# A change to a kernel

A Trainium2 kernel in raw Bass. Each change is traced through the code before it is run; then its result is given, and at the end why.

## The inputs

From the reference program:

~~~python
kernel_name = 'mk_xattn_ffn_d1_seqx_r8_90b915'
~~~

The reference program's inputs, by name, type and shape:

~~~text
x: float32 [2, 512, 128]
ctx_1024: float32 [2, 77, 128]
L0_xattn_Wq: float32 [128, 128]
L0_xattn_bq: float32 [128]
L0_xattn_Wk: float32 [128, 128]
L0_xattn_bk: float32 [128]
L0_xattn_Wv: float32 [128, 128]
L0_xattn_bv: float32 [128]
L0_xattn_Wo: float32 [128, 128]
L0_xattn_bo: float32 [128]
L0_ffn_switch_w: float32 [128, 8]
L0_ffn_switch_b: float32 [8]
L0_ffn_w1: float32 [8, 128, 512]
L0_ffn_b1: float32 [8, 512]
L0_ffn_w2: float32 [8, 512, 128]
L0_ffn_b2: float32 [8, 128]
~~~

## The kernel

This version passes the check below. Parts that the changes do not touch are left out, as marked.

~~~python
from contextlib import ExitStack
import numpy as np
import concourse.bass as bass
from concourse import mybir
P = 128
B, S, D = 2, 512, 128
SK = 77
H, DH = 16, 8
E, F = 8, 512
NTOK = B * S
C = NTOK // P
CB = S // P
G = 4
GD = D // G
HG = H // G
KT = 3
KR = -(-HG * SK // KT)
KC = KT * KR
FC = F // P
NX = C - 1
NT = E + NX
W1, W2 = 0, F
WB = 2 * F
WCOLS = 2 * F + FC
MEAN, RSTD, PROB, TOK = D, D + 1, D + 2, D + 3
ROW = D + 4
EPS = 1e-5
DIRECT = 4
AHEAD = 2
LEAD = 3
KW, KB, QB, IDENT = 0, D, D + G, D + G + 1
KMASK = IDENT + P
KSIGN = KMASK + HG
CTX = KSIGN + 1
NFIRST = CTX + B * SK
QW, VW, OW, RW = 0, D, 2 * D, 3 * D
NSECOND = 3 * D + E
VMASK = 0
DESC = VMASK + KT * P
TRI = DESC + E
JUMP = TRI + E * E
BASE = JUMP + E
TILE_NO = BASE + E
NCONST = TILE_NO + NX
TILES_PER = (1 - 2.0 ** -12) / P
ROUND = 1.5 * 2.0 ** 23
def first_constants():
    p = np.arange(P)
    t = np.zeros((P, P + HG + 1), np.float32)
    t[:, 0:P] = np.eye(P)
    for h in range(HG):
        t[:, P + h] = (p % GD) // DH == h
    t[:, P + HG] = -((p // GD) % 2)
    return t
def constants():
    t = np.zeros((P, NCONST), np.float32)
# ... lines 57 to 63 left out
    t[:, DESC:DESC + E] = E - e
    t[:, TRI:TRI + E * E] = P * (e[None, :] < e[:, None]).reshape(-1)
    t[:, JUMP:JUMP + E] = (E - 1) * P - P * e
    t[:, BASE:BASE + E] = P * e
    t[:, TILE_NO:TILE_NO + NX] = P * np.arange(NX)
    return t
def build_program(nc, x, w_first, w_second, rows_1, const, weights, b2, out):
    F32, F32R, BF16, I32 = mybir.dt.float32, mybir.dt.float32r, mybir.dt.bfloat16, mybir.dt.int32
    ALU, ACT, AX = mybir.AluOpType, mybir.ActivationFunctionType, mybir.AxisListType.X
    ctx = ExitStack()
    with ctx:
        def sb(name, shape, dt=F32):
            return ctx.enter_context(nc.sbuf_tensor(name, shape, dt))
        def sem(name):
            return ctx.enter_context(nc.semaphore(name))
# ... lines 79 to 96 left out
        rstd1 = sb("rstd1", [P, C])
        xn = sb("xn", [P, C, D])
        xnT = sb("xnT", [P, B, S])
        q_part = sb("q_part", [P, B, 2, S], F32R)
        q_stack = sb("q_stack", [P, B, G, S], F32R)
        kf = sb("kf", [P, G, B * SK])
# ... lines 103 to 119 left out
        before = sb("before", [P, E, E])
# ... lines 121 to 127 left out
        late = sb("late", [P, CB, E])
        slotf = sb("slotf", [P, C])
        slot = sb("slot", [P, C], I32)
        slot_no = sb("slot_no", [P, DIRECT * P])
        slot_no_i = sb("slot_no_i", [P, DIRECT * P], I32)
        shift2 = sb("shift2", [P, C])
        upto = sb("upto", [1, B, E])
        cmp_t = sb("cmp_t", [1, B, NX, E])
        owner_f = sb("owner_f", [1, B, NX])
        owner_s = sb("owner_s", [1, NX])
        owner = sb("owner", [1, NX], I32)
        blank = sb("blank", [P, ROW])
        shared = sb("shared", [P, B * KT * G * S])
        probs = shared[0:KR, :].rearrange("p (b t g s) -> p b t g s", b=B, t=KT, g=G)
        srow, sxn, sxnT, y_sb, o_sb = (
            shared[:, NT * at:NT * (at + n)].rearrange("p (i n) -> p i n", i=NT)
            for at, n in ((0, ROW), (ROW, D), (ROW + D, P), (ROW + D + P, D), (ROW + 2 * D + P, D)))
        hT = shared[:, NT * (ROW + 3 * D + P):NT * (ROW + 3 * D + P) + 3 * F].rearrange("p (i n) -> p i n", i=3)
        x1n, x1_part = xn, q_part
        one_hot = q_stack[:].rearrange("p b g s -> p (b g) s")
        w_sb = sb("w_sb", [P, NT, WCOLS])
        b2_sb = sb("b2_sb", [P, NT, D])
        pair = [ctx.enter_context(nc.psum_tensor(f"pair{i}", [P, 2, 512], F32)) for i in range(2)]
        bank = [ctx.enter_context(nc.psum_tensor(f"bank{i}", [P, 512], F32)) for i in range(4)]
        k_ps, v_ps = pair
        xT_ps = [bank[0], bank[1]]
        q_ps = bank[2]
        stack_ps = [bank[0], bank[3]]
        att_ps = [bank[1], bank[2]]
        y_ps = [[bank[0][:, c * D:(c + 1) * D] for c in range(CB)],
                [t[:, 0:D] for t in (bank[3], bank[1], pair[0][:, 0, :], pair[0][:, 1, :])]]
        x1T_ps = [[bank[3][:, c * P:(c + 1) * P] for c in range(CB)],
                  [t[:, 0:P] for t in (pair[1][:, 0, :], pair[1][:, 1, :], bank[3], bank[1])]]
        logit_ps = [bank[1], bank[2]]
        rank_bank = [bank[0], pair[0][:, 0, :]]
        rank_ps = [t[:, 0:CB * E].rearrange("p (c e) -> p c e", c=CB) for t in rank_bank]
        count_ps = [t[:, CB * E:CB * E + E] for t in rank_bank]
        mean_ps = pair[1][:, 1, KT * P:KT * P + E]
        h_ps = [pair[1][:, 0, :], pair[1][:, 1, :]]
        direct_ps = bank[0]
        t_ps = [bank[0], bank[1]]
        f_ps = [bank[2], bank[3]]
        slots_dram = nc.dram_tensor("slots_dram", (NT * P, ROW), F32).ap()
        x_in = [sem(f"x_in{b}") for b in range(B)]
        first_in, second_in, cst_in, brow_in = sem("first_in"), sem("second_in"), sem("cst_in"), sem("brow_in")
        w_in, b2_in = sem("w_in"), sem("b2_in")
        wx_in = [sem(f"wx_in{i}") for i in range(NX)]
        slot_no_ok, shift2_ok, x1n_ok, x1_high_ok = sem("slot_no_ok"), sem("shift2_ok"), sem("x1n_ok"), sem("x1_high_ok")
        x1_low_ok, one_hot_ok, direct_ok, direct_copied = (sem("x1_low_ok"), sem("one_hot_ok"), sem("direct_ok"),
                                                           sem("direct_copied"))
        blank_ok, blanked, stored = sem("blank_ok"), sem("blanked"), sem("stored")
        sent = [sem("sent"), sem("sent_last")]
# ... lines 180 to 193 left out
        score_ok, prob_ok, att_ok, att_copied = sem("score_ok"), sem("prob_ok"), sem("att_ok"), sem("att_copied")
        y_ok, x1_ok, aggr2_ok, rstd2_ok = sem("y_ok"), sem("x1_ok"), sem("aggr2_ok"), sem("rstd2_ok")
        x1T_ok, x1T_copied, logit_ok, logit_read = sem("x1T_ok"), sem("x1T_copied"), sem("logit_ok"), sem("logit_read")
        lsub_ok, sig_ok, chosen_ok, rank_ok, rank_read = (sem("lsub_ok"), sem("sig_ok"), sem("chosen_ok"),
                                                          sem("rank_ok"), sem("rank_read"))
        slot_ok, owner_ok, prob_row_ok = sem("slot_ok"), sem("owner_ok"), sem("prob_row_ok")
        sxn_ok, sT_ok, sT_copied, h_ok, gelu_ok, f_ok, f_read, o_ok = (
            sem("sxn_ok"), sem("sT_ok"), sem("sT_copied"), sem("h_ok"), sem("gelu_ok"), sem("f_ok"),
            sem("f_read"), sem("o_ok"))
        units = [(0, t, pr) for pr in range(2) for t in range(KT)] + [(1, t, pr) for t in range(KT) for pr in range(2)]
        ATT_AFTER = {(b, t): 1 + max(n for n, u in enumerate(units) if u[:2] == (b, t)) for b in range(B) for t in range(KT)}
        ACT_STACKS = (0, 2)
        srow_parts = [(DIRECT, DIRECT + 3), (0, DIRECT), (DIRECT + 3, NT)]
        block = ctx.enter_context(nc.Block())
        @block.sync
        def _(sp):
            xv = x.rearrange("(c p) d -> p c d", p=P)
            sp.dma_start(x_sb[:, 0:CB, :], xv[:, 0:CB, :]).then_inc(x_in[0], 16)
            sp.dma_start(w2nd[:], w_second).then_inc(second_in, 16)
            sp.dma_start(x_sb[:, CB:C, :], xv[:, CB:C, :]).then_inc(x_in[1], 16)
            sp.dma_start(cst[:], const).then_inc(cst_in, 16)
            sp.dma_start(brow[:], rows_1.to_broadcast([P, 2 * D + E])).then_inc(brow_in, 16)
            sp.wait_ge(blank_ok, 2)
            sp.dma_start(slots_dram.rearrange("(n p) r -> p n r", p=P), blank[:].unsqueeze(1).to_broadcast([P, NT, ROW])
                         ).then_inc(blanked, 16)
            for e in range(0, E, 2):
                sp.dma_start(w_sb[:, e:e + 2, :], weights[e:e + 2].rearrange("e p n -> p e n")).then_inc(w_in, 16)
            sp.dma_start(b2_sb[:, 0:E, :], b2.rearrange("e d -> (e d)").unsqueeze(0).to_broadcast([P, E * D])
                         .rearrange("p (e d) -> p e d", e=E)).then_inc(b2_in, 16)
            sp.wait_ge(sent[0], 16 * (CB + 1))
            sp.wait_ge(sent[1], 16 * (CB - 1))
            for i, (a, z) in enumerate(srow_parts):
                sp.dma_start(srow[:, a:z, :], slots_dram[a * P:z * P, :].rearrange("(n p) r -> p n r", p=P)
                             ).then_inc(srow_in[i], 16)
            sp.wait_ge(owner_ok, 1)
            for i in range(NX):
                e = sp.value_load(owner[0:1, i:i + 1], min_val=0, max_val=E - 1)
                sp.dma_start(w_sb[:, E + i, :], weights[bass.ds(e, 1)].rearrange("e p n -> p (e n)")).then_inc(wx_in[i], 16)
                sp.dma_start(b2_sb[:, E + i, :], b2[bass.ds(e, 1)].to_broadcast([P, D])).then_inc(wx_in[i], 16)
        @block.gpsimd
        def _(pool):
            gp = nc.gpsimd
            gp.memset(heat[:], -0.5).then_inc(heat_ok, 1)
            gp.memset(half[:], -0.5).then_inc(half_ok, 1)
            gp.memset(ctxrep[:, :, HG * SK:KC], 0.0).then_inc(ctxrep_ok, 1)
            gp.memset(sel[:].bitcast(F32), 0.0).then_inc(sel_zero, 1)
            gp.memset(blank[:], 0.0).then_inc(blank_ok, 1)
            pool.wait_ge(blank_ok, 1)
            gp.memset(blank[:, TOK:TOK + 1].bitcast(I32), NTOK).then_inc(blank_ok, 1)
            gp.iota(rows[:, :, TOK:TOK + 1].bitcast(I32).rearrange("p c o -> p (c o)"), pattern=[[P, C]], base=0,
                    channel_multiplier=1).then_inc(tok_ok, 1)
            gp.memset(mean_w[:], 1.0 / D).then_inc(ones_ok, 1)
            gp.memset(kblk[:, :, :, HG * SK:KC].bitcast(F32), 0.0).then_inc(kblk_ok, 1)
            gp.memset(tri_bf[:], 1.0).then_inc(tri_ok, 1)
            for b in range(B):
                cs = slice(b * CB, (b + 1) * CB)
                pool.wait_ge(aggr_ok, b + 1)
                gp.tensor_scalar(var_eps[:, cs], ln1[:, cs, 1], EPS, None, ALU.add).then_inc(pool_step, 1)
                pool.wait_ge(pool_step, b + 1)
                if b == 0:
                    pool.wait_ge(half_ok, 1)
                gp.tensor_tensor(rstd1[:, cs], var_eps[:, cs], half[:, cs], ALU.pow).then_inc(rstd_ok, 1)
            pool.wait_ge(tri_ok, 1)
            gp.affine_select(out=tri_bf[:, 0:P], in_=tri_bf[:, 0:P], compare_op=ALU.is_gt, fill=0.0, base=0,
                             pattern=[[1, P]], channel_multiplier=-1).then_inc(tri_ok, 1)
            pool.wait_ge(brow_in, 16)
            pool.wait_ge(cst_in, 16)
            gp.tensor_tensor(bvm[:], cst[0:KR, VMASK:VMASK + KT * P].rearrange("p (t n) -> p t n", t=KT),
                             brow[0:KR, 0:D].unsqueeze(1).to_broadcast([KR, KT, P]), ALU.mult).then_inc(bvm_ok, 1)
            for b in range(B):
                cs = slice(b * CB, (b + 1) * CB)
                pool.wait_ge(xn_ok, (b + 1) * CB)
                gp.tensor_tensor(x_sb[:, cs, :], x_sb[:, cs, :], brow[:, D:2 * D].unsqueeze(1).to_broadcast([P, CB, D]),
                                 ALU.add).then_inc(xb_ok, 1)
            gp.iota(slot_no_i[:], pattern=[[1, DIRECT * P]], base=0, channel_multiplier=0).then_inc(slot_no_ok, 1)
            pool.wait_ge(slot_no_ok, 1)
            gp.tensor_copy(slot_no[:], slot_no_i[:]).then_inc(slot_no_ok, 1)
            for n in range(C // 2):
                cs = slice(2 * n, 2 * n + 2)
                pool.wait_ge(aggr2_ok, n + 1)
                gp.tensor_scalar(var_eps[:, cs], rows[:, cs, RSTD], EPS, None, ALU.add).then_inc(pool_step, 1)
                pool.wait_ge(pool_step, B + n + 1)
                gp.tensor_tensor(rows[:, cs, RSTD], var_eps[:, cs], half[:, cs], ALU.pow).then_inc(rstd2_ok, 1)
            pool.wait_ge(blanked, 16)
            pool.wait_ge(tok_ok, 1)
            for b in range(B):
                pool.wait_ge(rstd2_ok, (b + 1) * CB // 2)
                pool.wait_ge(prob_row_ok, b + 1)
                pool.wait_ge(slot_ok, b + 1)
                for c in range(b * CB, (b + 1) * CB):
                    gp.indirect_dma_start(slots_dram, bass.IndirectOffsetOnAxis(ap=slot[:, c:c + 1], axis=0),
                                          rows[:, c, :], None, bounds_check=NT * P - 1, oob_is_err=False
                                          ).then_inc(sent[c > CB], 16)
            for i in range(NT):
                pool.wait_ge(o_ok, i + 1)
                gp.indirect_dma_start(out, bass.IndirectOffsetOnAxis(ap=srow[:, i, TOK:TOK + 1].bitcast(I32), axis=0),
                                      o_sb[:, i, :], None, bounds_check=NTOK - 1, oob_is_err=False).then_inc(stored, 16)
            pool.wait_ge(stored, 16 * NT)
        @block.vector
        def _(dve):
            v = nc.vector
            steps = [0]
            def note(ins):
                steps[0] += 1
                ins.then_inc(dve_step, 1)
                return steps[0]
            def need(step):
                dve.wait_ge(dve_step, step)
            def done(ins):
                need(note(ins))
            def normalise_first(b):
                dve.wait_ge(rstd_ok, b + 1)
                for c in range(b * CB, (b + 1) * CB):
                    v.tensor_scalar(xn[:, c, :], x_sb[:, c, :], ln1[:, c, 0:1], rstd1[:, c:c + 1],
                                    ALU.subtract, ALU.mult).then_inc(xn_ok, 1)
            def moments(b):
                dve.wait_ge(x_in[b], 16)
                for c in range(b * CB, (b + 1) * CB):
                    ins = v.bn_stats(stats[:, c, :], x_sb[:, c, :])
                done(ins)
                for c in range(b * CB, (b + 1) * CB):
                    ins = v.bn_aggr(ln1[:, c, :], stats[:, c, :])
                ins.then_inc(aggr_ok, 1)
            def split_low(b):
                dve.wait_ge(qhi_ok, b + 1)
                v.scalar_tensor_tensor(q_part[:, b, 1, :], q_ps[:], w1st[:, QB:QB + 1], q_part[:, b, 0, :].bitcast(F32),
                                       ALU.add, ALU.subtract).then_inc(qlo_ok, 1)
            def copy_stack(n):
                dve.wait_ge(stack_ok, n + 1)
                v.tensor_copy(q_stack[:, n // G, n % G, :], stack_ps[n % 2][:]).then_inc(stacked[n % 2], 1)
# ... lines 324 to 342 left out
            def mask_keys(b):
                dve.wait_ge(kpart_ok, 1)
                for h in range(HG):
                    v.tensor_scalar(kblk[:, b, :, h * SK:(h + 1) * SK], kb[:, b], w1st[:, KMASK + h:KMASK + h + 1], None,
                                    ALU.mult).then_inc(kblk_ok, 1)
# ... lines 348 to 354 left out
            copy_stack(1)
            v.tensor_tensor(rw_c[:], w2nd[:, RW:RW + E], mean_ps, ALU.subtract).then_inc(rw_ok, 1)
            normalise_first(1)
            def add_value_bias(b):
                dve.wait_ge(v_read, B)
                dve.wait_ge(bvm_ok, 1)
                v.tensor_tensor(vblk[:, b].rearrange("p t n -> p (t n)"), vtmp[:, b, :],
                                bvm[:].rearrange("p t n -> p (t n)"), ALU.add).then_inc(vblk_ok, 1)
# ... lines 363 to 372 left out
            def add_residual(n):
                dve.wait_ge(y_ok, CB)
                dve.wait_ge(xb_ok, 1)
                v.tensor_tensor(rows[:, n, 0:D], y_ps[0][n], x_sb[:, n, :], ALU.add).then_inc(x1_ok, 1)
            def x1_stats(n):
                dve.wait_ge(x1_ok, n + 1)
                return v.bn_stats(stats[:, n, :], rows[:, n, 0:D])
            def x1_moments(n):
                for m in (n, n + 1):
                    ins = v.bn_aggr(rows[:, m, MEAN:RSTD + 1], stats[:, m, :])
                ins.then_inc(aggr2_ok, 1)
            bc = [P, CB, E]
            rows_of = [slice(b * CB, (b + 1) * CB) for b in range(B)]
            def choose(b):
                cs = rows_of[b]
                dve.wait_ge(logit_ok, CB * (b + 1))
                dve.wait_ge(rstd2_ok, (b + 1) * CB // 2)
                v.tensor_tensor(logit[:, cs, :], logit_ps[b][:, 0:CB * E].rearrange("p (c e) -> p c e", c=CB),
                                rows[:, cs, RSTD:RSTD + 1].to_broadcast(bc), ALU.mult).then_inc(logit_read, 1)
                dve.wait_ge(logit_read, b + 1)
                done(v.tensor_tensor(logit[:, cs, :], logit[:, cs, :],
                                     brow[:, 2 * D:2 * D + E].unsqueeze(1).to_broadcast(bc), ALU.add))
                done(v.tensor_reduce(lmax[:, cs], logit[:, cs, :], AX, ALU.max))
                big = lmax[:, cs].unsqueeze(2).to_broadcast(bc)
                store_shift(b)
                is_big = note(v.tensor_tensor(eq[:, cs, :], logit[:, cs, :], big, ALU.is_equal))
                v.tensor_tensor(lsub[:, cs, :], logit[:, cs, :], big, ALU.subtract).then_inc(lsub_ok, 1)
                need(is_big)
                done(v.tensor_tensor(eq[:, cs, :], eq[:, cs, :], cst[:, DESC:DESC + E].unsqueeze(1).to_broadcast(bc), ALU.mult))
                done(v.tensor_reduce(first[:, cs], eq[:, cs, :], AX, ALU.max))
                v.tensor_tensor(chosen[:, cs, :], eq[:, cs, :], first[:, cs].unsqueeze(2).to_broadcast(bc),
                                ALU.is_equal).then_inc(chosen_ok, 1)
            def prob_reciprocal(b):
                dve.wait_ge(sig_ok, 2 * (b + 1))
                return note(v.reciprocal(lexp[:, rows_of[b], :], sig[:, 1, rows_of[b], :]))
            def prob_exp(b):
                cs = rows_of[b]
                return note(v.tensor_tensor(lexp[:, cs, :], lexp[:, cs, :], sig[:, 0, cs, :], ALU.mult))
            def prob_sum(b):
                return note(v.tensor_reduce(lsum[:, rows_of[b]], lexp[:, rows_of[b], :], AX, ALU.add))
            def prob_store(b):
                v.reciprocal(rows[:, rows_of[b], PROB], lsum[:, rows_of[b]]).then_inc(prob_row_ok, 1)
            def tiles_before(b):
                return note(v.scalar_tensor_tensor(
                    before[:], rounded[:, b, :].unsqueeze(1).to_broadcast([P, E, E]), ROUND,
                    cst[:, TRI:TRI + E * E].rearrange("p (e f) -> p e f", e=E), ALU.subtract, ALU.mult))
            def sum_before(b):
                return note(v.tensor_reduce(opened[:, b, :], before[:], AX, ALU.add))
            def in_slots(b):
                return note(v.tensor_scalar(extra[:, b, :], rounded[:, b, :], ROUND, float(P), ALU.subtract, ALU.mult))
            def store_slots(b, s8):
                with nc.allow_low_precision(reason="slot numbers are whole and small"):
                    v.tensor_reduce(slot[:, rows_of[b]], s8, AX, ALU.add).then_inc(slot_ok, 1)
                return note(v.tensor_reduce(slotf[:, rows_of[b]], s8, AX, ALU.add))
            def store_shift(b):
                cs = rows_of[b]
                v.scalar_tensor_tensor(shift2[:, cs], rows[:, cs, MEAN], -1.0, rows[:, cs, RSTD], ALU.mult, ALU.mult
                                       ).then_inc(shift2_ok, 1)
            def low_part(b):
                dve.wait_ge(x1_high_ok, b + 1)
                v.tensor_tensor(x1_part[:, b, 1, :], x1n[:, rows_of[b], :].rearrange("p c d -> p (c d)"),
                                x1_part[:, b, 0, :].bitcast(F32), ALU.subtract).then_inc(x1_low_ok, 1)
            def mark_slots(n):
                if n == 0:
                    dve.wait_ge(slot_no_ok, 2)
                v.tensor_scalar(one_hot[:, n, :], slot_no[:], slotf[:, n:n + 1], None, ALU.is_equal).then_inc(one_hot_ok, 1)
            base4 = cst[:, BASE:BASE + E].unsqueeze(1).to_broadcast(bc)
            dve.wait_ge(att_ok, 1)
            for c in range(CB):
                v.tensor_copy(attT[:, 0, c * P:(c + 1) * P], att_ps[0][:, c * P:(c + 1) * P]).then_inc(att_copied, 1)
            add_residual(0)
            add_residual(1)
            x1_stats(0)
            pair_ok = note(x1_stats(1))
            add_residual(2)
            add_residual(3)
            need(pair_ok)
            x1_moments(0)
# ... lines 451 to 456 left out
            choose(0)
            s8 = slot8[:, rows_of[0], :]
            need(prob_reciprocal(0))
            exp_ok = prob_exp(0)
# ... lines 461 to 470 left out
            step = sum_before(0)
            v.scalar_tensor_tensor(late[:], rank_ps[0], P - 0.5, chosen[:, rows_of[0], :], ALU.is_gt, ALU.mult
                                   ).then_inc(rank_read, 1)
            need(step)
            step = note(v.tensor_tensor(jump[:, 0, :], opened[:, 0, :], cst[:, JUMP:JUMP + E], ALU.add))
            s_ok = note(v.tensor_tensor(s8, s8, chosen[:, rows_of[0], :], ALU.mult))
            dve.wait_ge(rank_read, 1)
            need(step)
            step = note(v.tensor_tensor(late[:], late[:], jump[:, 0, :].unsqueeze(1).to_broadcast(bc), ALU.mult))
# ... lines 480 to 488 left out
            need(pair_ok)
            x1_moments(CB)
            done(x1_stats(CB + 3))
            x1_moments(CB + 2)
            v.tensor_scalar(thresh1[:], extra[:, 0, :], P - 0.5, None, ALU.add)
            note(v.tensor_tensor(total[:], opened[:, 0, E - 1:E], extra[:, 0, E - 1:E], ALU.add))
            note(v.tensor_tensor(adjust[:], opened[:, 0, :], extra[:, 0, :], ALU.add))
            step = note(v.tensor_scalar(round1[:], extra[:, 0, :], -1.0 / P, ROUND, ALU.mult, ALU.add))
            need(step)
            v.tensor_copy(upto[:, 0, :], adjust[0:1, :])
            step = note(v.tensor_scalar(opened[:, 0, :], adjust[:], total[:], -1.0, ALU.subtract, ALU.mult))
            need(slots0_ok)
            mark_slots(0)
            mark_slots(1)
            choose(1)
            cs = rows_of[1]
            s8 = slot8[:, cs, :]
            need(prob_reciprocal(1))
            exp_ok = prob_exp(1)
            dve.wait_ge(rank_ok, 2)
            step = note(v.scalar_tensor_tensor(rounded[:, 1, :], count_ps[1], TILES_PER, round1[:], ALU.mult, ALU.add))
            is_late = note(v.tensor_tensor(late[:], rank_ps[1], thresh1[:].unsqueeze(1).to_broadcast(bc), ALU.is_gt))
            need(step)
            step = tiles_before(1)
            s_ok = note(v.scalar_tensor_tensor(s8, rank_ps[1], P - 0.5, jump[:, 0, :].unsqueeze(1).to_broadcast(bc),
                                               ALU.is_gt, ALU.mult))
# ... lines 515 to 522 left out
            s_ok = note(v.tensor_tensor(s8, s8, base4, ALU.add))
            need(is_late)
            step = note(v.tensor_tensor(late[:], late[:], jump[:, 1, :].unsqueeze(1).to_broadcast(bc), ALU.mult))
            need(s_ok)
            s_ok = note(v.tensor_tensor(s8, s8, chosen[:, cs, :], ALU.mult))
            sum_ok = prob_sum(1)
            need(s_ok)
            step = note(v.tensor_tensor(s8, s8, late[:], ALU.add))
            need(sum_ok)
            prob_store(1)
            need(step)
            slots1_ok = store_slots(1, s8)
            low_part(0)
            mark_slots(2)
            mark_slots(3)
            low_part(1)
            need(slots1_ok)
            for n in range(CB, C):
                mark_slots(n)
            need(in_slots(1))
            done(v.tensor_tensor(upto[:, 1, :], opened[0:1, 1, :], extra[0:1, 1, :], ALU.add))
            done(v.tensor_scalar(upto[:, 1, :], upto[:, 1, :], total[0:1, :], None, ALU.add))
            done(v.tensor_tensor(cmp_t[:], upto[:].unsqueeze(2).to_broadcast([1, B, NX, E]),
                                 cst[0:1, TILE_NO:TILE_NO + NX].unsqueeze(1).unsqueeze(3).to_broadcast([1, B, NX, E]), ALU.is_le))
            done(v.tensor_reduce(owner_f[:], cmp_t[:], AX, ALU.add))
            done(v.scalar_tensor_tensor(owner_s[:], owner_f[:, 0, :], E - 0.5, owner_f[:, 0, :], ALU.is_lt, ALU.mult))
            done(v.tensor_tensor(owner_s[:], owner_s[:], owner_f[:, 1, :], ALU.add))
            v.tensor_scalar(owner[:], owner_s[:], float(E - 1), None, ALU.min).then_inc(owner_ok, 1)
            def srow_arrived(i):
                for n, (a, z) in enumerate(srow_parts):
                    if i == a:
                        dve.wait_ge(srow_in[n], 16)
            def normalise(i):
                srow_arrived(i)
                v.tensor_scalar(sxn[:, i, :], srow[:, i, 0:D], srow[:, i, MEAN:MEAN + 1], srow[:, i, RSTD:RSTD + 1],
                                ALU.subtract, ALU.mult).then_inc(sxn_ok, 1)
            def copy_T(i):
                dve.wait_ge(sT_ok, i - DIRECT + 1)
                v.tensor_copy(sxnT[:, i, :], t_ps[i % 2][:, 0:P]).then_inc(sT_copied, 1)
            def add_b2(i):
                dve.wait_ge(f_ok, i + 1)
                if i == 0:
                    dve.wait_ge(b2_in, 16)
                if i >= E:
                    dve.wait_ge(wx_in[i - E], 32)
                v.tensor_tensor(y_sb[:, i, :], f_ps[i % 2][:, 0:D], b2_sb[:, i, :], ALU.add).then_inc(f_read, 1)
            def finish(i):
                if i < DIRECT:
                    srow_arrived(i)
                dve.wait_ge(f_read, i + 1)
                v.scalar_tensor_tensor(o_sb[:, i, :], y_sb[:, i, :], srow[:, i, PROB:PROB + 1], srow[:, i, 0:D],
                                       ALU.mult, ALU.add).then_inc(o_ok, 1)
            add_b2(0)
            for i in range(DIRECT, DIRECT + LEAD):
                normalise(i)
            add_b2(1)
            finish(0)
            finish(1)
            for i in range(2, NT):
                if i + AHEAD < NT:
                    copy_T(i + AHEAD)
                if i + AHEAD + LEAD < NT:
                    normalise(i + AHEAD + LEAD)
                add_b2(i)
                finish(i)
        @block.scalar
        def _(act):
            a = nc.scalar
            act.dma_start(w1st[:], w_first).then_inc(first_in, 16)
            act.wait_ge(half_ok, 1)
            a.activation(warm[:, 0:1], half[:, 0:1], ACT.Sigmoid)
            act.wait_ge(first_in, 16)
            a.copy(wkrep[:], w1st[:, KW:KW + D].rearrange("p (g d) -> p g d", g=G).unsqueeze(2).to_broadcast([P, G, 4, GD])
                   ).then_inc(wkrep_ok, 1)
            for b in range(B):
                a.copy(ctxrep[:, b, 0:HG * SK].rearrange("p (h k) -> p h k", h=HG),
                       w1st[:, CTX + b * SK:CTX + (b + 1) * SK].unsqueeze(1).to_broadcast([P, HG, SK])).then_inc(ctxrep_ok, 1)
            def split_high(b):
                act.wait_ge(q_ok, b + 1)
                a.activation(q_part[:, b, 0, :], q_ps[:], ACT.Identity, bias=w1st[:, QB:QB + 1]).then_inc(qhi_ok, 1)
            def copy_stack(n):
                act.wait_ge(stack_ok, n + 1)
                a.copy(q_stack[:, n // G, n % G, :], stack_ps[n % 2][:]).then_inc(stacked[n % 2], 1)
            def sigmoid(n):
                b, t, pr = units[n]
                act.wait_ge(score_ok, n + 1)
                a.activation(probs[:, b, t, 2 * pr:2 * pr + 2, :], pair[n % 2][0:KR, :, :], ACT.Sigmoid,
                             scale=float(DH) ** -0.5).then_inc(prob_ok, 1)
            def copy_x1T(b):
                for c in range(CB):
                    act.wait_ge(x1T_ok, b * CB + c + 1)
                    a.copy(xnT[:, b, c * P:(c + 1) * P], x1T_ps[b][c]).then_inc(x1T_copied, 1)
            def router_sigmoids(b):
                cs = slice(b * CB, (b + 1) * CB)
                act.wait_ge(lsub_ok, b + 1)
                for k, sign in enumerate((1.0, -1.0)):
                    a.activation(sig[:, k, cs, :], lsub[:, cs, :], ACT.Sigmoid, scale=sign).then_inc(sig_ok, 1)
            act.wait_ge(xT_ok, 1)
            a.copy(xnT[:, 0, :], xT_ps[0][:]).then_inc(xT_copied, 1)
            split_high(0)
            copy_stack(ACT_STACKS[0])
            for n in range(len(units)):
                sigmoid(n)
                if n == 0:
                    copy_stack(ACT_STACKS[1])
                if n == 2:
                    split_high(1)
            def normalise_x1(b):
                act.wait_ge(shift2_ok, b + 1)
                for n in range(b * CB, (b + 1) * CB):
                    a.activation(x1n[:, n, :], rows[:, n, 0:D], ACT.Identity, scale=rows[:, n, RSTD:RSTD + 1],
                                 bias=shift2[:, n:n + 1]).then_inc(x1n_ok, 1)
            def high_part(b):
                act.wait_ge(x1n_ok, CB * (b + 1))
                a.activation(x1_part[:, b, 0, :], x1n[:, b * CB:(b + 1) * CB, :].rearrange("p c d -> p (c d)"), ACT.Copy
                             ).then_inc(x1_high_ok, 1)
            normalise_x1(0)
            router_sigmoids(0)
            act.wait_ge(att_ok, B)
            for c in range(CB):
                a.copy(attT[:, 1, c * P:(c + 1) * P], att_ps[1][:, c * P:(c + 1) * P]).then_inc(att_copied, 1)
            for n in range(CB, C):
                act.wait_ge(y_ok, n + 1)
                a.copy(rows[:, n, 0:D], y_ps[1][n - CB]).then_inc(x1_ok, 1)
            copy_x1T(1)
            high_part(0)
            router_sigmoids(1)
            normalise_x1(1)
            high_part(1)
            a.activation(warm[:, 1:2], half[:, 0:1], ACT.Gelu_apprx_tanh)
            act.wait_ge(direct_ok, 1)
            for i in range(DIRECT):
                a.copy(sxnT[:, i, :], direct_ps[:, i * P:(i + 1) * P]).then_inc(direct_copied, 1)
            for i in range(NT):
                act.wait_ge(h_ok, i + 1)
                if i >= 3:
                    act.wait_ge(f_ok, i - 2)
                if i >= E:
                    act.wait_ge(wx_in[i - E], 32)
                for k in range(FC):
                    a.activation(hT[:, i % 3, k * P:(k + 1) * P], h_ps[i % 2][:, k * P:(k + 1) * P], ACT.Gelu_apprx_tanh,
                                 bias=w_sb[:, i, WB + k:WB + k + 1]).then_inc(gelu_ok, 1)
        @block.tensor
        def _(pe):
            mm, tr = nc.tensor.matmul, nc.tensor.transpose
            ident = w1st[:, IDENT:IDENT + P]
            ones_bf = tri_bf[:, P:2 * P]
            def all_stacked(last):
                for par in range(2):
                    if (n := (last + 2 - par) // 2) > 0:
                        pe.wait_ge(stacked[par], n)
            def transpose_x(b):
                for c in range(CB):
                    pe.wait_ge(xn_ok, b * CB + c + 1)
                    ins = tr(xT_ps[b][:, c * P:(c + 1) * P], xn[:, b * CB + c, :], ident)
                ins.then_inc(xT_ok, 1)
            def project_q(b):
                pe.wait_ge(xT_copied, b + 1)
                pe.wait_ge(second_in, 16)
                if b:
                    pe.wait_ge(qlo_ok, b)
                mm(q_ps[:], w2nd[:, QW:QW + D], xnT[:, b, :], start=True, stop=True).then_inc(q_ok, 1)
            def stack_q(n):
                b, g = n // G, n % G
                if g == 0:
                    pe.wait_ge(qlo_ok, b + 1)
                if n == 0:
                    pe.wait_ge(sel_ok, 2)
                if n >= 2:
                    pe.wait_ge(stacked[n % 2], n // 2)
                for k in range(2):
                    ins = mm(stack_ps[n % 2][:], sel[:, k, g].rearrange("p r d -> p (r d)"), q_part[:, b, k, :],
                             start=(k == 0), stop=(k == 1))
                ins.then_inc(stack_ok, 1)
            def score(n):
                b, t, pr = units[n]
                if n == 0:
                    pe.wait_ge(kblk_ok, 1 + HG)
                if b and units[n - 1][0] == 0:
                    pe.wait_ge(kblk_ok, 1 + HG * B)
                if n == 1:
# ... lines 704 to 707 left out
                for j in range(2):
                    g = 2 * pr + j
                    all_stacked(b * G + g)
                    ins = mm(pair[n % 2][0:KR, j, :], kblk[:, b, g, t * KR:(t + 1) * KR], q_stack[:, b, g, :],
                             start=True, stop=True)
                ins.then_inc(score_ok, 1)
            def attend(b, t):
                pe.wait_ge(prob_ok, ATT_AFTER[b, t])
                if t == 0:
                    pe.wait_ge(vblk_ok, B)
                    pe.wait_ge([xT_copied, qlo_ok][b], B)
                for g in range(G):
                    ins = mm(att_ps[b][g * GD:(g + 1) * GD, :], vblk[:, b, t, g * GD:(g + 1) * GD],
                             probs[:, b, t, g, :], start=(t == 0), stop=(t == KT - 1))
                if t == KT - 1:
                    ins.then_inc(att_ok, 1)
            def project_out(b, cs):
                for c in cs:
                    if b == 0:
                        all_stacked(2 * G - 1)
                    pe.wait_ge(att_copied, b * CB + c + 1)
                    mm(y_ps[b][c], attT[:, b, c * P:(c + 1) * P], w2nd[:, OW:OW + D], start=(b == 0), stop=True
                       ).then_inc(y_ok, 1)
            def start_residual(cs):
                for c in cs:
                    (x1T_held, logit_held, score_held, score_held)[c]()
                    pe.wait_ge(xb_ok, B)
                    mm(y_ps[1][c], ident, x_sb[:, CB + c, :], start=True, stop=False)
            def x1T_held():
                pe.wait_ge(x1T_copied, CB)
            def logit_held():
                pe.wait_ge(logit_read, 1)
            def score_held():
                pe.wait_ge(prob_ok, len(units))
            def transpose_x1(b, cs):
                for c in cs:
                    n = b * CB + c
                    if b:
                        score_held()
                        if c >= 2:
                            pe.wait_ge(x1_ok, CB + c - 1)
                    else:
                        all_stacked(2 * G - 1)
                    pe.wait_ge(x1_ok, n + 1)
                    tr(x1T_ps[b][c], rows[:, n, 0:D], ident).then_inc(x1T_ok, 1)
            def router(b, cs):
                for c in cs:
                    n = b * CB + c
                    if c == 0:
                        pe.wait_ge(rw_ok, 1)
                        if b == 0:
                            pe.wait_ge(att_copied, CB)
                        else:
                            pe.wait_ge(att_copied, 2 * CB)
                    pe.wait_ge(x1T_copied, n + 1)
                    mm(logit_ps[b][:, c * E:(c + 1) * E], xnT[:, b, c * P:(c + 1) * P], rw_c[:], start=True, stop=True
                       ).then_inc(logit_ok, 1)
            def rank(b):
                pe.wait_ge(chosen_ok, b + 1)
                pe.wait_ge(tri_ok, 2)
                pe.wait_ge(heat_ok, 1)
                pe.wait_ge(x1_ok, CB * (b + 1))
                ch = chosen[:].rearrange("p c e -> p (c e)")
                at, w = b * CB * E, CB * E
                acc = rank_bank[b]
                mm(acc[:, 0:w], tri_bf[:, 0:P], ch[:, at:at + w], start=True, stop=False, skip_group_check=True)
                for s in range(1, CB):
                    mm(acc[:, s * E:w], ones_bf, ch[:, at:at + w - s * E], start=False, stop=False, skip_group_check=True)
                if b:
                    for c in range(CB):
                        mm(rank_ps[b], ones_bf, chosen[:, c, :].unsqueeze(1).to_broadcast([P, CB, E]), start=False,
                           stop=False, skip_group_check=True)
                mm(count_ps[b], ones_bf, heat[:, 0:E], start=False, stop=False, skip_group_check=True)
                for c in range((b + 1) * CB):
                    ins = mm(count_ps[b], ones_bf, chosen[:, c, :], start=False, stop=(c == (b + 1) * CB - 1),
                             skip_group_check=True)
                ins.then_inc(rank_ok, 1)
            def keep_warm(bank_free, n):
                for _ in range(n):
                    mm(bank_free, heat[:, 0:P], heat[:], start=True, stop=True)
            every = range(CB)
            pe.wait_ge(heat_ok, 1)
            keep_warm(q_ps[:], 9)
            pe.wait_ge(first_in, 16)
            pe.wait_ge(wkrep_ok, 1)
            for g in range(G):
                ins = mm(k_ps[:, g // 2, (g % 2) * B * SK:(g % 2 + 1) * B * SK], wkrep[:, g].rearrange("p r d -> p (r d)"),
                         w1st[:, CTX:CTX + B * SK], start=True, stop=True)
            ins.then_inc(k_ok, 1)
            def project_v(b):
                for t in range(KT):
                    ins = mm(v_ps[0:KR, b, t * P:(t + 1) * P], ctxrep[:, b, t * KR:(t + 1) * KR], w2nd[:, VW:VW + D],
                             start=True, stop=True)
                return ins
            pe.wait_ge(ctxrep_ok, B + 1)
            pe.wait_ge(second_in, 16)
# ... lines 804 to 806 left out
            pe.wait_ge(ones_ok, 1)
            mm(mean_ps, mean_w[:], w2nd[:, RW:RW + E], start=True, stop=True).then_inc(v_ok, 1)
            project_q(0)
            keep_warm(bank[1][:], 7)
            stack_q(0)
            stack_q(1)
# ... lines 813 to 837 left out
            attend(1, 0)
            router(0, every)
            attend(1, 1)
            attend(1, 2)
            rank(0)
            start_residual(every)
            project_out(1, every)
            for step in range(CB + 1):
                if step < CB:
                    transpose_x1(1, [step])
                if step:
                    router(1, [step - 1])
            keep_warm(bank[3][:], 4)
            rank(1)
            keep_warm(bank[3][:], 5)
            pe.wait_ge(rank_read, 1)
            for n in range(C):
                pe.wait_ge(x1_low_ok, n // CB + 1)
                pe.wait_ge(one_hot_ok, n + 1)
                for k in range(2):
                    part = x1_part[:, n // CB, k, (n % CB) * P:(n % CB + 1) * P]
                    ins = mm(direct_ps[:], part, one_hot[:, n, :], start=(n == 0 and k == 0), stop=(n == C - 1 and k == 1))
            ins.then_inc(direct_ok, 1)
            def transpose_slots(i):
                pe.wait_ge(sxn_ok, i - DIRECT + 1)
                if i >= DIRECT + 2:
                    pe.wait_ge(sT_copied, i - DIRECT - 1)
                elif i == DIRECT:
                    pe.wait_ge(direct_copied, DIRECT)
                tr(t_ps[i % 2][:, 0:P], sxn[:, i, :], ident).then_inc(sT_ok, 1)
            def up(i):
                if i < DIRECT:
                    pe.wait_ge(direct_copied, i + 1)
                else:
                    pe.wait_ge(sT_copied, i - DIRECT + 1)
                if i == 0:
                    pe.wait_ge(w_in, 16 * E // 2)
                if i >= E:
                    pe.wait_ge(wx_in[i - E], 32)
                if i >= 2:
                    pe.wait_ge(gelu_ok, FC * (i - 1))
                for k in range(FC):
                    ins = mm(h_ps[i % 2][:, k * P:(k + 1) * P], w_sb[:, i, W1 + k * P:W1 + (k + 1) * P], sxnT[:, i, :],
                             start=True, stop=True)
                ins.then_inc(h_ok, 1)
            def down(i):
                if i >= 2:
                    pe.wait_ge(f_read, i - 1)
                for k in range(FC):
                    pe.wait_ge(gelu_ok, FC * i + k + 1)
                    ins = mm(f_ps[i % 2][:, 0:D], hT[:, i % 3, k * P:(k + 1) * P], w_sb[:, i, W2 + k * D:W2 + (k + 1) * D],
                             start=(k == 0), stop=(k == FC - 1))
                ins.then_inc(f_ok, 1)
            for i in range(NT):
                up(i)
                if DIRECT <= i + AHEAD < NT:
                    transpose_slots(i + AHEAD)
                if i >= 1:
                    down(i - 1)
            down(NT - 1)
def kernel(x, ctx_1024, L0_xattn_Wq, L0_xattn_bq, L0_xattn_Wk, L0_xattn_bk, L0_xattn_Wv, L0_xattn_bv, L0_xattn_Wo,
           L0_xattn_bo, L0_ffn_switch_w, L0_ffn_switch_b, L0_ffn_w1, L0_ffn_b1, L0_ffn_w2, L0_ffn_b2):
    import concourse.bacc as bacc
    from concourse.bass_utils import run_bass_kernel_spmd
    a = np.asarray
    cat = np.concatenate
    w1, w2, b1 = a(L0_ffn_w1), a(L0_ffn_w2), a(L0_ffn_b1)
    arrays = {
        "tokens": a(x).reshape(NTOK, D),
        "w_first": cat([a(L0_xattn_Wk).T, np.tile(a(L0_xattn_bk).reshape(G, 1, GD), (1, 4, 1)).reshape(G, P).T,
                        a(L0_xattn_bq).reshape(D, 1), first_constants(), a(ctx_1024).reshape(B * SK, D).T], axis=1),
        "w_second": cat([a(L0_xattn_Wq).T, a(L0_xattn_Wv).T, a(L0_xattn_Wo).T, a(L0_ffn_switch_w)], axis=1),
        "bias_row": cat([a(L0_xattn_bv), a(L0_xattn_bo), a(L0_ffn_switch_b)]).reshape(1, 2 * D + E),
        "const": constants(),
        "weights": cat([w1, w2.reshape(E, FC, P, D).transpose(0, 2, 1, 3).reshape(E, P, F),
                        b1.reshape(E, FC, P).transpose(0, 2, 1)], axis=2),
        "b2": a(L0_ffn_b2),
    }
    arrays = {k: np.ascontiguousarray(v) for k, v in arrays.items()}
    nc = bacc.Bacc("TRN2", target_bir_lowering=False, num_devices=1)
    aps = [nc.dram_tensor(k, v.shape, mybir.dt.from_np(v.dtype), kind="ExternalInput").ap() for k, v in arrays.items()]
    out = nc.dram_tensor("result", (NTOK, D), mybir.dt.float32, kind="ExternalOutput").ap()
    build_program(nc, *aps, out)
    r = run_bass_kernel_spmd(nc, [arrays], core_ids=[0])
    return r.results[0]["result"].reshape(B, S, D)
~~~

## The check

Each version is built for the chip and then run in the instruction-level simulator with its race detector on. The run must end, and the outputs must be finite and agree with the reference within bounds. A version can fail by a data race, a semaphore race, a deadlock, NaN or inf, wrong values, a read of memory that it has not written, or a refusal by the build. The simulator fills memory that was never written with NaN and refuses most reads of bytes that still belong to an earlier tile.

## Change 1, to the kernel above

~~~diff
--- before.py
+++ after.py
@@ -25,7 +25,7 @@
 MEAN, RSTD, PROB, TOK = D, D + 1, D + 2, D + 3
 ROW = D + 4
 EPS = 1e-5
-DIRECT = 4
+DIRECT = 3
 AHEAD = 2
 LEAD = 3
 KW, KB, QB, IDENT = 0, D, D + G, D + G + 1
@@ -143,7 +143,7 @@
             shared[:, NT * at:NT * (at + n)].rearrange("p (i n) -> p i n", i=NT)
             for at, n in ((0, ROW), (ROW, D), (ROW + D, P), (ROW + D + P, D), (ROW + 2 * D + P, D)))
         hT = shared[:, NT * (ROW + 3 * D + P):NT * (ROW + 3 * D + P) + 3 * F].rearrange("p (i n) -> p i n", i=3)
-        x1n, x1_part = xn, q_part
+        x1n, x1_part = xn, q_part[:, 0]
         one_hot = q_stack[:].rearrange("p b g s -> p (b g) s")
         w_sb = sb("w_sb", [P, NT, WCOLS])
         b2_sb = sb("b2_sb", [P, NT, D])
@@ -164,7 +164,7 @@
         count_ps = [t[:, CB * E:CB * E + E] for t in rank_bank]
         mean_ps = pair[1][:, 1, KT * P:KT * P + E]
         h_ps = [pair[1][:, 0, :], pair[1][:, 1, :]]
-        direct_ps = bank[0]
+        direct_ps = bank[0][:, 0:DIRECT * P]
         t_ps = [bank[0], bank[1]]
         f_ps = [bank[2], bank[3]]
         slots_dram = nc.dram_tensor("slots_dram", (NT * P, ROW), F32).ap()
@@ -428,14 +428,14 @@
                 cs = rows_of[b]
                 v.scalar_tensor_tensor(shift2[:, cs], rows[:, cs, MEAN], -1.0, rows[:, cs, RSTD], ALU.mult, ALU.mult
                                        ).then_inc(shift2_ok, 1)
-            def low_part(b):
-                dve.wait_ge(x1_high_ok, b + 1)
-                v.tensor_tensor(x1_part[:, b, 1, :], x1n[:, rows_of[b], :].rearrange("p c d -> p (c d)"),
-                                x1_part[:, b, 0, :].bitcast(F32), ALU.subtract).then_inc(x1_low_ok, 1)
+            def low_part():
+                dve.wait_ge(x1_high_ok, 1)
+                v.tensor_tensor(x1_part[:, 1, :], x1n[:, rows_of[1], :].rearrange("p c d -> p (c d)"),
+                                x1_part[:, 0, :].bitcast(F32), ALU.subtract).then_inc(x1_low_ok, 1)
             def mark_slots(n):
                 if n == 0:
                     dve.wait_ge(slot_no_ok, 2)
-                v.tensor_scalar(one_hot[:, n, :], slot_no[:], slotf[:, n:n + 1], None, ALU.is_equal).then_inc(one_hot_ok, 1)
+                v.tensor_scalar(one_hot[:, n, 0:DIRECT * P], slot_no[:], slotf[:, n:n + 1], None, ALU.is_equal).then_inc(one_hot_ok, 1)
             base4 = cst[:, BASE:BASE + E].unsqueeze(1).to_broadcast(bc)
             dve.wait_ge(att_ok, 1)
             for c in range(CB):
@@ -498,8 +498,8 @@
             v.tensor_copy(upto[:, 0, :], adjust[0:1, :])
             step = note(v.tensor_scalar(opened[:, 0, :], adjust[:], total[:], -1.0, ALU.subtract, ALU.mult))
             need(slots0_ok)
-            mark_slots(0)
-            mark_slots(1)
+            for n in range(CB - 1):
+                mark_slots(n)
             choose(1)
             cs = rows_of[1]
             s8 = slot8[:, cs, :]
@@ -532,10 +532,8 @@
             prob_store(1)
             need(step)
             slots1_ok = store_slots(1, s8)
-            low_part(0)
-            mark_slots(2)
-            mark_slots(3)
-            low_part(1)
+            mark_slots(CB - 1)
+            low_part()
             need(slots1_ok)
             for n in range(CB, C):
                 mark_slots(n)
@@ -632,11 +630,6 @@
                 for n in range(b * CB, (b + 1) * CB):
                     a.activation(x1n[:, n, :], rows[:, n, 0:D], ACT.Identity, scale=rows[:, n, RSTD:RSTD + 1],
                                  bias=shift2[:, n:n + 1]).then_inc(x1n_ok, 1)
-            def high_part(b):
-                act.wait_ge(x1n_ok, CB * (b + 1))
-                a.activation(x1_part[:, b, 0, :], x1n[:, b * CB:(b + 1) * CB, :].rearrange("p c d -> p (c d)"), ACT.Copy
-                             ).then_inc(x1_high_ok, 1)
-            normalise_x1(0)
             router_sigmoids(0)
             act.wait_ge(att_ok, B)
             for c in range(CB):
@@ -645,10 +638,11 @@
                 act.wait_ge(y_ok, n + 1)
                 a.copy(rows[:, n, 0:D], y_ps[1][n - CB]).then_inc(x1_ok, 1)
             copy_x1T(1)
-            high_part(0)
+            normalise_x1(0)
             router_sigmoids(1)
             normalise_x1(1)
-            high_part(1)
+            act.wait_ge(x1n_ok, C)
+            a.activation(x1_part[:, 0, :], x1n[:, CB:C, :].rearrange("p c d -> p (c d)"), ACT.Copy).then_inc(x1_high_ok, 1)
             a.activation(warm[:, 1:2], half[:, 0:1], ACT.Gelu_apprx_tanh)
             act.wait_ge(direct_ok, 1)
             for i in range(DIRECT):
@@ -847,16 +841,24 @@
                     transpose_x1(1, [step])
                 if step:
                     router(1, [step - 1])
+            def send_direct(n):
+                pe.wait_ge(one_hot_ok, n + 1)
+                if n < CB:
+                    pe.wait_ge(x1n_ok, n + 1)
+                    if n == 0:
+                        pe.wait_ge(rank_read, 1)
+                    return mm(direct_ps, x1n[:, n, :], one_hot[:, n, 0:DIRECT * P].bitcast(F32), start=(n == 0), stop=False)
+                pe.wait_ge(x1_low_ok, 1)
+                for k in range(2):
+                    ins = mm(direct_ps, x1_part[:, k, (n - CB) * P:(n - CB + 1) * P], one_hot[:, n, 0:DIRECT * P],
+                             start=False, stop=(n == C - 1 and k == 1))
+                return ins
+            for n in range(CB - 1):
+                send_direct(n)
+            rank(1)
             keep_warm(bank[3][:], 4)
-            rank(1)
-            keep_warm(bank[3][:], 5)
-            pe.wait_ge(rank_read, 1)
-            for n in range(C):
-                pe.wait_ge(x1_low_ok, n // CB + 1)
-                pe.wait_ge(one_hot_ok, n + 1)
-                for k in range(2):
-                    part = x1_part[:, n // CB, k, (n % CB) * P:(n % CB + 1) * P]
-                    ins = mm(direct_ps[:], part, one_hot[:, n, :], start=(n == 0 and k == 0), stop=(n == C - 1 and k == 1))
+            for n in range(CB - 1, C):
+                ins = send_direct(n)
             ins.then_inc(direct_ok, 1)
             def transpose_slots(i):
                 pe.wait_ge(sxn_ok, i - DIRECT + 1)
~~~

### Trace

1. The diff, in order:
   - `DIRECT` goes from 4 to 3. It sizes `slot_no`/`slot_no_i`, `srow_parts`, the ACT copies after `direct_ok`, and the wait counts in `copy_T`, `transpose_slots` and `up`.
   - `x1_part` becomes `q_part[:, 0]`, shape [P, 2, S].
   - `direct_ps` becomes bank[0] columns 0:384.
   - `low_part` works on batch 1 only, with one `x1_low_ok` increment.
   - `mark_slots` writes `one_hot[:, n, 0:384]`.
   - DVE marks tiles 0..2 before `choose(1)`, tile 3 after `store_slots(1, s8)`, then `low_part()`, then 4..7.
   - ACT drops `high_part`, moves `normalise_x1(0)` after `copy_x1T(1)`, and copies the batch 1 high part once.
   - PE gains `send_direct`: tiles 0..2 before `rank(1)`, then four warm matmuls, then 3..7.

2. Shapes under DIRECT = 3. `slot_no` is [P, 384], and `one_hot` is a [P, 8, 512] view of `q_stack` whose slice 0:384 matches it. The output of 384 fp32 is 1536 bytes, within one 2 KiB bank as the Trainium skill's PSUM page requires. `srow_parts` becomes (3,6), (0,3), (6,15), which covers all NT = 15 tiles. These fit.

3. New operands in `send_direct`. For n < 4, `x1n[:, n, :]` is F32 [P,128] and the moving operand is bitcast to F32; both are fp32 SBUF operands. For n >= 4 both are F32R. `start` is set only at n = 0. `rank(1)` between them targets pair[0], and the warm matmuls target bank[3], so bank[0]'s bits are not cleared midway. The zero region on that page is one bank, so the open sum survives.

4. Does `send_direct(0..2)` before `rank(1)` make a cycle? It waits `one_hot_ok` 1..3, supplied by DVE's three marks before `choose(1)`, which need `slots0_ok` from rank(0). It waits `x1n_ok` 1..3 from `normalise_x1(0)`, which follows `copy_x1T(1)`; those copies need batch 1 transposes issued earlier on PE. `choose(1)` needs `logit_ok` 8, also issued earlier by `router(1, ...)`. `rank_read` comes from the `late` read after rank(0). No cycle appears in the printed lines.

5. Does the last `send_direct` group get its inputs? DVE raises `one_hot_ok` to 4 before `low_part()`, which waits `x1_high_ok` 1. ACT raises that after `x1n_ok` reaches 8; that needs `shift2_ok` 2 from `choose(1)`, already past. `x1_low_ok` reaches 1, then tiles 4..7 bring `one_hot_ok` to 8. PE reaches n = 7 and raises `direct_ok`. ACT's three copies raise `direct_copied` to 3. The counts of the new first half agree.

6. Is the bank[0] start safe? `add_residual` read `y_ps[0]` earlier on DVE, and rank(0)'s reading ends in `rank_read`, which n = 0 awaits. Likewise the removal of the batch 0 high and low parts takes away their writers and both their waits together; no remaining reader uses batch 0 of `x1_part`.

7. Next is the part the diff does not rewrite but DIRECT controls: the expert loop on PE.
   - i = 0: `up(0)`. The test `DIRECT <= i + AHEAD` is 3 <= 2, false. No `down`.
   - i = 1: `up(1)`. The test is 3 <= 3, true, so `transpose_slots(3)` is issued, then `down(0)`.
   - Before the change the test at i = 1 was 4 <= 3, false, so `down(0)` came first and the first transpose came at i = 2.

8. What does `transpose_slots(3)` wait on? `pe.wait_ge(sxn_ok, i - DIRECT + 1)` is `sxn_ok >= 1`, and then `direct_copied >= 3`. The only printed increment of `sxn_ok` is in `normalise`. DVE's printed order at the tail is:
   - `add_b2(0)`
   - `for i in range(DIRECT, DIRECT + LEAD): normalise(i)`, i.e. 3, 4, 5
   - `add_b2(1)`, `finish(0)`, `finish(1)`, then the loop.

   `add_b2(0)` opens with `dve.wait_ge(f_ok, 1)`. The increment of `f_ok` is at the end of `down(i)` on PE, and the first is `down(0)`.

9. Could either side go on? PE stands at `transpose_slots(3)` needing `sxn_ok` 1, with `down(0)` behind it in its stream. DVE stands at `add_b2(0)` needing `f_ok` 1, with `normalise(3)` behind it. Neither wait can be met by another engine: ACT raises only `gelu_ok` there, and Pool waits on `o_ok`. An instruction behind an unmet wait in the same stream is not issued, and the PE reordering that the tensor engine page describes pulls only weight loads ahead, not matmuls. So the two engines wait on each other, on every schedule. Before the change DVE got `f_ok` 1 from `down(0)` at i = 1 and then normalised tile 4 for the transpose at i = 2, so the cycle is new.

10. Other places of the same loop, briefly. DVE's `copy_T(i + AHEAD)` runs from i = 2, hence tiles 4..14, eleven increments. `copy_T(3)` is missing, while `up(14)` would need `sT_copied >= 12`: a second hang, and `sxnT[:, 3, :]` would hold no transposed tile. `normalise` covers 3, 4, 5 and then 7 onward, since i = 2 gives 2 + 2 + 3 = 7; tile 6 is skipped, and with it DVE's wait for `srow_parts` entry (6, 15). All these lie behind the first stop.

11. Weighing. The routing, one-hot and split-precision changes close in the printed lines (constants and score are partly left out, which does not bear on this). The DIRECT-dependent schedule does not: `transpose_slots(3)` before `down(0)` against `add_b2(0)` before `normalise(3)` is certain and is met first. The missing `copy_T(3)` and `normalise(6)` come later and cannot be reached. The forecast is a hang in the first expert tiles.

Verdict before the run: it deadlocks (chance of passing: 2 in 100).

### Result

The version deadlocked.

~~~text
DeadlockException: Deadlock detected!
simulate(): machine quiescent with 9 timeline(s) still parked — deadlock:
  Core 0: PE waits for DVE, DVE waits for PE.
  Core 0: PE is stuck at I-1258 (EventSemaphore, just before kernel.py:869): sxn_ok (Sem182) is 0 and must be >= 1. DVE I-613 (TensorScalarPtr, kernel.py:555) would add 1, but comes 2 instructions after I-610, where DVE is stuck; 10 more instructions would add to it.
  Core 0: DVE is stuck at I-610 (EventSemaphore, just before kernel.py:566): f_ok (Sem187) is 0 and must be >= 1. PE I-1267 (Matmult, kernel.py:890) would add 1, but comes 5 instructions after I-1258, where PE is stuck; 14 more instructions would add to it.
  Core 0: ACT is stuck at I-810 (Activation, kernel.py:657): h_ok (Sem185) is 2 and must be >= 3. PE I-1273 (Matmult, kernel.py:882) would add 1, but comes 10 instructions after I-1258, where PE is stuck; 12 more instructions would add to it.
  Core 0: SP is stuck at I-1522 (EventSemaphore, just after kernel.py:232): barrier_Pool_Activation_PE_DVE_SP_release (Sem97) is 0 and must be >= 1. PL I-1525 (EventSemaphore) would add 4, but comes 33 instructions after I-287, where PL is stuck.
  Core 0: PL is stuck at I-287 (RegisterMove, just before kernel.py:289): o_ok (Sem189) is 0 and must be >= 1. DVE I-620 (TensorScalarPtr, kernel.py:571) wou
~~~

## Trying a fix

Steps 7 to 9 found this fault: PE at I-1258 needs `sxn_ok` 1 and DVE at I-610 needs `f_ok` 1. The repair must also supply `copy_T(3)` and `normalise(6)`, missing by step 10, so the DVE loop starts at `DIRECT - AHEAD`.

~~~diff
--- before.py
+++ after.py
@@ -571,11 +571,10 @@
                 v.scalar_tensor_tensor(o_sb[:, i, :], y_sb[:, i, :], srow[:, i, PROB:PROB + 1], srow[:, i, 0:D],
                                        ALU.mult, ALU.add).then_inc(o_ok, 1)
-            add_b2(0)
             for i in range(DIRECT, DIRECT + LEAD):
                 normalise(i)
-            add_b2(1)
-            finish(0)
-            finish(1)
-            for i in range(2, NT):
+            for i in range(DIRECT - AHEAD):
+                add_b2(i)
+                finish(i)
+            for i in range(DIRECT - AHEAD, NT):
                 if i + AHEAD < NT:
                     copy_T(i + AHEAD)
~~~

Tiles 3, 4 and 5 are normalised before `add_b2(0)`. The loop from 1 then copies tiles 3 to 14 and normalises 6 to 14: twelve increments each, including the wait for `(6, 15)`. `transpose_slots(5)` and `up(3)` get `sT_copied` 1 before `add_b2(1)` can block DVE. The moved normalisations wait only for row loads independent of `f_ok`. A wrong value in the reordered first half, hidden by the deadlock, is the remaining risk, and it looks small. Chance of passing: 90 in 100.

The patched version passed the check.

The pass confirms the new order of DVE's tail, with twelve increments each of `sxn_ok` and `sT_copied`, and shows no second fault in the reordered first half; the patched version was not run on a chip. The patch cures the fault and keeps the whole change. It gives up a little freedom: `add_b2(0)` now waits behind all three early normalisations, though the cycle needs only `normalise(3)` ahead of it.

## Why change 1 failed

The deciding rule comes from the code: each engine meets its waits in stream order, and each needed increment lay behind the other engine's unmet wait. With `DIRECT` at 4, PE issued `down(0)` before its first transpose, so DVE's order was safe. A chip would hang too, by the code; the Trainium skill's debugging page names unsatisfiable semaphore waits as a cause of hangs. Not run on a chip.

The trace in hindsight. Steps 7 to 9 decided it, and they hold. The message also bears out step 10's skipped `normalise(6)`: one increment from DVE I-613 and 10 more make 11 of `sxn_ok`, for tiles 3, 4, 5 and 7 to 14. Behind the first stop, `transpose_slots(14)` would need 12 of these at i = 12, before `up(14)` is reached (not run). The patched version has neither second fault: `normalise` covers 3 to 5 and then 6 to 14, and `copy_T` covers 3 to 14. Step 6 rested partly on left-out DVE lines for the other reads of bank 0; the patched version keeps those lines and passes.

To carry over. When a constant that sets where a software pipeline starts is changed, rerun the first trips of both engines' loops by hand, comparing each wait with what stands before its increment. Then count that every tile from the new start is covered.
